# Reordering of the layer-1 matmuls, row fetches, products and rectifiers across the PE, ACT and DVE streams in the steady step and the last step

A Trainium2 kernel in raw Bass, reviewed for correctness before it was run.

## The reference

~~~python
import numpy as np
import jax
import jax.numpy as jnp
def _softmax(x, axis=-1):
    return jax.nn.softmax(x, axis=axis)
def _gelu(x):
    return jax.nn.gelu(x, approximate=True)
def _silu(x):
    return jax.nn.silu(x)
def _sigmoid(x):
    return jax.nn.sigmoid(x)
def _layernorm(x, axis=-1, eps=1e-05):
    m = jnp.mean(x, axis=axis, keepdims=True)
    v = jnp.var(x, axis=axis, keepdims=True)
    return (x - m) / jnp.sqrt(v + eps)
def _scatter_add(tgt, idx, src, axis=0):
    return tgt.at[idx].add(src)
def _segment_sum(src, seg, n):
    return jax.ops.segment_sum(src, seg, n)
kernel_name = 'mk_dlrm_tower_d1_rec_r8_5e5980'
def setup_inputs(seed: int=0):
    np.random.seed(seed)
    _w = jnp.asarray
    def _rec_inputs():
        import jax
        import jax.numpy as jnp
        _tk = jax.random.key(seed)
        ids = jnp.stack([jax.random.randint(jax.random.fold_in(_tk, 200 + f), (2048,), 0, v, jnp.int32) for f, v in enumerate([1000, 1250, 12500, 125000, 1000, 1000, 12500, 1250, 1000, 12500, 12500, 12500, 1250, 1000, 12500, 1250, 12500, 1000, 12500, 1250, 1250, 1250, 1250, 1000, 1250, 1000])], axis=1)
        tbl_0 = 0.05 * jax.random.normal(jax.random.fold_in(_tk, 500 + 0), (1000, 128), jnp.float32)
        tbl_1 = 0.05 * jax.random.normal(jax.random.fold_in(_tk, 500 + 1), (1250, 128), jnp.float32)
        tbl_2 = 0.05 * jax.random.normal(jax.random.fold_in(_tk, 500 + 2), (12500, 128), jnp.float32)
        tbl_3 = 0.05 * jax.random.normal(jax.random.fold_in(_tk, 500 + 3), (125000, 128), jnp.float32)
        tbl_4 = 0.05 * jax.random.normal(jax.random.fold_in(_tk, 500 + 4), (1000, 128), jnp.float32)
        tbl_5 = 0.05 * jax.random.normal(jax.random.fold_in(_tk, 500 + 5), (1000, 128), jnp.float32)
        tbl_6 = 0.05 * jax.random.normal(jax.random.fold_in(_tk, 500 + 6), (12500, 128), jnp.float32)
        tbl_7 = 0.05 * jax.random.normal(jax.random.fold_in(_tk, 500 + 7), (1250, 128), jnp.float32)
        tbl_8 = 0.05 * jax.random.normal(jax.random.fold_in(_tk, 500 + 8), (1000, 128), jnp.float32)
        tbl_9 = 0.05 * jax.random.normal(jax.random.fold_in(_tk, 500 + 9), (12500, 128), jnp.float32)
        tbl_10 = 0.05 * jax.random.normal(jax.random.fold_in(_tk, 500 + 10), (12500, 128), jnp.float32)
        tbl_11 = 0.05 * jax.random.normal(jax.random.fold_in(_tk, 500 + 11), (12500, 128), jnp.float32)
        tbl_12 = 0.05 * jax.random.normal(jax.random.fold_in(_tk, 500 + 12), (1250, 128), jnp.float32)
        tbl_13 = 0.05 * jax.random.normal(jax.random.fold_in(_tk, 500 + 13), (1000, 128), jnp.float32)
        tbl_14 = 0.05 * jax.random.normal(jax.random.fold_in(_tk, 500 + 14), (12500, 128), jnp.float32)
        tbl_15 = 0.05 * jax.random.normal(jax.random.fold_in(_tk, 500 + 15), (1250, 128), jnp.float32)
        tbl_16 = 0.05 * jax.random.normal(jax.random.fold_in(_tk, 500 + 16), (12500, 128), jnp.float32)
        tbl_17 = 0.05 * jax.random.normal(jax.random.fold_in(_tk, 500 + 17), (1000, 128), jnp.float32)
        tbl_18 = 0.05 * jax.random.normal(jax.random.fold_in(_tk, 500 + 18), (12500, 128), jnp.float32)
        tbl_19 = 0.05 * jax.random.normal(jax.random.fold_in(_tk, 500 + 19), (1250, 128), jnp.float32)
        tbl_20 = 0.05 * jax.random.normal(jax.random.fold_in(_tk, 500 + 20), (1250, 128), jnp.float32)
        tbl_21 = 0.05 * jax.random.normal(jax.random.fold_in(_tk, 500 + 21), (1250, 128), jnp.float32)
        tbl_22 = 0.05 * jax.random.normal(jax.random.fold_in(_tk, 500 + 22), (1250, 128), jnp.float32)
        tbl_23 = 0.05 * jax.random.normal(jax.random.fold_in(_tk, 500 + 23), (1000, 128), jnp.float32)
        tbl_24 = 0.05 * jax.random.normal(jax.random.fold_in(_tk, 500 + 24), (1250, 128), jnp.float32)
        tbl_25 = 0.05 * jax.random.normal(jax.random.fold_in(_tk, 500 + 25), (1000, 128), jnp.float32)
        _rk = jax.random.fold_in(_tk, 7)
        r_dense_features = -0.000520686 + 1.00062 * jax.random.normal(jax.random.fold_in(_rk, 101), (2048, 128), jnp.float32)
        W_top1 = 0.0405887 * jax.random.normal(jax.random.fold_in(_tk, 801), (607, 512), jnp.float32)
        W_top2 = 0.0441942 * jax.random.normal(jax.random.fold_in(_tk, 802), (512, 256), jnp.float32)
        W_top3 = 0.0625 * jax.random.normal(jax.random.fold_in(_tk, 803), (256, 1), jnp.float32)
        b_top1 = jnp.zeros((512,), jnp.float32)
        b_top2 = jnp.zeros((256,), jnp.float32)
        return (r_dense_features, ids, tbl_0, tbl_1, tbl_2, tbl_3, tbl_4, tbl_5, tbl_6, tbl_7, tbl_8, tbl_9, tbl_10, tbl_11, tbl_12, tbl_13, tbl_14, tbl_15, tbl_16, tbl_17, tbl_18, tbl_19, tbl_20, tbl_21, tbl_22, tbl_23, tbl_24, tbl_25, W_top1, b_top1, W_top2, b_top2, W_top3)
    r_dense_features, ids, tbl_0, tbl_1, tbl_2, tbl_3, tbl_4, tbl_5, tbl_6, tbl_7, tbl_8, tbl_9, tbl_10, tbl_11, tbl_12, tbl_13, tbl_14, tbl_15, tbl_16, tbl_17, tbl_18, tbl_19, tbl_20, tbl_21, tbl_22, tbl_23, tbl_24, tbl_25, W_top1, b_top1, W_top2, b_top2, W_top3 = _rec_inputs()
    def _L0_rec_setup():
        import jax, jax.numpy as jnp
        import numpy as np
        F = 26
        N = F + 1
        _TRIU_I, _TRIU_J = np.triu_indices(N, k=1)
        key = jax.random.key(seed)
        k1, k2 = jax.random.split(key)
        B, D = (2048, 128)
        dense_features = jax.random.normal(k1, (B, D), dtype=jnp.float32)
        sparse_features = jax.random.normal(k2, (B, F, D), dtype=jnp.float32)
        return {'dense_features': dense_features, 'sparse_features': sparse_features}
    _L0_rec_all = _L0_rec_setup()
    _L0_rec_in = {k: v for k, v in _L0_rec_all.items() if k in ()}
    del _L0_rec_all
    return {'r_dense_features': r_dense_features, 'ids': ids, 'tbl_0': tbl_0, 'tbl_1': tbl_1, 'tbl_2': tbl_2, 'tbl_3': tbl_3, 'tbl_4': tbl_4, 'tbl_5': tbl_5, 'tbl_6': tbl_6, 'tbl_7': tbl_7, 'tbl_8': tbl_8, 'tbl_9': tbl_9, 'tbl_10': tbl_10, 'tbl_11': tbl_11, 'tbl_12': tbl_12, 'tbl_13': tbl_13, 'tbl_14': tbl_14, 'tbl_15': tbl_15, 'tbl_16': tbl_16, 'tbl_17': tbl_17, 'tbl_18': tbl_18, 'tbl_19': tbl_19, 'tbl_20': tbl_20, 'tbl_21': tbl_21, 'tbl_22': tbl_22, 'tbl_23': tbl_23, 'tbl_24': tbl_24, 'tbl_25': tbl_25, 'W_top1': W_top1, 'b_top1': b_top1, 'W_top2': W_top2, 'b_top2': b_top2, 'W_top3': W_top3}
def reference(r_dense_features, ids, tbl_0, tbl_1, tbl_2, tbl_3, tbl_4, tbl_5, tbl_6, tbl_7, tbl_8, tbl_9, tbl_10, tbl_11, tbl_12, tbl_13, tbl_14, tbl_15, tbl_16, tbl_17, tbl_18, tbl_19, tbl_20, tbl_21, tbl_22, tbl_23, tbl_24, tbl_25, W_top1, b_top1, W_top2, b_top2, W_top3):
    import jax
    import jax.numpy as jnp
    def _L0_rec_ref(dense_features, sparse_features):
        import jax, jax.numpy as jnp
        import numpy as np
        F = 26
        N = F + 1
        _TRIU_I, _TRIU_J = np.triu_indices(N, k=1)
        combined = jnp.concatenate([dense_features[:, None, :], sparse_features], axis=1)
        interactions = jnp.einsum('bnd,bmd->bnm', combined, combined)
        interactions_flat = interactions[:, _TRIU_I, _TRIU_J]
        return jnp.concatenate([dense_features, interactions_flat], axis=1)
    e = jnp.stack([tbl_0[ids[:, 0]], tbl_1[ids[:, 1]], tbl_2[ids[:, 2]], tbl_3[ids[:, 3]], tbl_4[ids[:, 4]], tbl_5[ids[:, 5]], tbl_6[ids[:, 6]], tbl_7[ids[:, 7]], tbl_8[ids[:, 8]], tbl_9[ids[:, 9]], tbl_10[ids[:, 10]], tbl_11[ids[:, 11]], tbl_12[ids[:, 12]], tbl_13[ids[:, 13]], tbl_14[ids[:, 14]], tbl_15[ids[:, 15]], tbl_16[ids[:, 16]], tbl_17[ids[:, 17]], tbl_18[ids[:, 18]], tbl_19[ids[:, 19]], tbl_20[ids[:, 20]], tbl_21[ids[:, 21]], tbl_22[ids[:, 22]], tbl_23[ids[:, 23]], tbl_24[ids[:, 24]], tbl_25[ids[:, 25]]], axis=1)
    z = _L0_rec_ref(r_dense_features, e)
    z = z.reshape(z.shape[0], -1)
    h = jnp.concatenate([z, r_dense_features], axis=1)
    h = jnp.maximum(h @ W_top1 + b_top1, 0.0)
    h = jnp.maximum(h @ W_top2 + b_top2, 0.0)
    y = h @ W_top3
    return y
_drawn_inputs = setup_inputs
def setup_inputs(seed=0):
    import zlib
    import numpy as np
    out = dict(_drawn_inputs(seed))
    spreads = {'b_top1': (0.0, 0.1), 'b_top2': (0.0, 0.1)}
    factors = {}
    for name, (base, spread) in spreads.items():
        noise = np.random.default_rng([zlib.crc32(name.encode()), seed]).standard_normal(out[name].shape)
        drawn = base * np.exp(spread * noise) if base else spread * noise
        out[name] = jnp.asarray(drawn.astype(out[name].dtype))
    for name, factor in factors.items():
        out[name] = (out[name] * factor).astype(out[name].dtype)
    return out
~~~

## The kernel before

This version passed the check below.

~~~python
from contextlib import ExitStack
import concourse.bass as bass
from concourse import mybir
P = 128
ALU = mybir.AluOpType
ACT = mybir.ActivationFunctionType
F32 = mybir.dt.float32
I32 = mybir.dt.int32
F16 = mybir.dt.float16
U32 = mybir.dt.uint32
F32R = mybir.dt.float32r
SPREAD = (5, 6, 9, 24, 26)
def dlrm_tower(nc, dense, ids, tables, w1, w1_laid, b1, w2, b2, w3, out):
    B, D = dense.shape
    F = len(tables)
    N = F + 1
    H1, H2 = w1.shape[1], w2.shape[1]
    M1, M2 = H1 // P, H2 // P
    L2 = M1 * M2
    PAIRS = N * (N - 1) // 2
    R = 2 * P
    ROUNDS = B // R
    assert D == P and B % (2 * R) == 0 and w1.shape[0] == 2 * D + PAIRS
    PASSES = ROUNDS // 2
    Q = 4
    QS = P // Q
    J = N - 1
    JG = -(-J // Q)
    jcount = [min(JG, J - g * JG) for g in range(Q)]
    HALF = QS // 2
    ACT_Q = 3
    NA, ND = ACT_Q * Q + 1, (Q - ACT_Q) * Q
    rest = [f for f in range(N) if f not in SPREAD]
    groups = []
    for f in rest:
        g = groups[-1] if groups else None
        if g and len(g) < 4 and (len(g) == 1 or f - g[-1] == g[1] - g[0]):
            g.append(f)
        else:
            groups.append([f])
    NG = len(groups)
    X = len(SPREAD)
    V = tables[SPREAD[0] - 1].shape[0]
    KT = 8
    KP = V // KT
    assert V == KP * KT and KP <= P and all(tables[f - 1].shape[0] == V for f in SPREAD)
    KH = KT // 2
    EARLY = 3
    IN_LAYER1, IN_LAYER2, IN_TILE, AFTER = [0], [1], list(range(2, X - 2)), [X - 2, X - 1]
    with ExitStack() as ctx:
        def sb(name, shape, dt=F32):
            return ctx.enter_context(nc.sbuf_tensor(name, shape, dt))
        def ps(name, shape):
            return ctx.enter_context(nc.psum_tensor(name, shape, F32))
        def sem(name):
            return ctx.enter_context(nc.semaphore(name))
        ident = sb("ident", [P, P])
        ones = sb("ones", [P, P])
        idx = [sb(f"idx{v}", [P, F], I32) for v in range(4)]
        rows = [sb(f"rows{u}", [P, len(rest), D]) for u in range(2)]
        vecs = [sb(f"vecs{s}", [P, 2, P, N]) for s in range(2)]
        inter = sb("inter", [P, JG + 1, P])
        x_hi = sb("x_hi", [P, JG + 1, R], F32R)
        x_lo = sb("x_lo", [P, JG + 1, R], F32R)
        w_hi = sb("w_hi", [P, JG + 1, H1], F32R)
        w_lo = sb("w_lo", [P, JG + 1, H1], F32R)
        w2_sb = sb("w2_sb", [P, M1, H2])
        w3_sb = sb("w3_sb", [P, M2])
        b1_sb = sb("b1_sb", [P, M1])
        b2_sb = sb("b2_sb", [P, M2])
        h1_sb = sb("h1_sb", [P, M1, R])
        h2_sb = sb("h2_sb", [P, M2, R])
        y_sb = sb("y_sb", [P, B // P])
        y_rows = sb("y_rows", [B // P, P])
        ids_all = h1_sb[:, 0:2, :].rearrange("p m r -> p (m r)")[:, 0:B // P * F].bitcast(I32).rearrange(
            "p (t f) -> p t f", f=F)
        w_dense2 = sb("w_dense2", [P, H1])
        ids_f = w_dense2[:, 0:B // P * X].rearrange("p (t k) -> p t k", k=X)
        ids_t = sb("ids_t", [X, B], F16)
        pick_f = inter[0:X, 0:X, :]
        pick = sb("pick", [X, X, P], F16)
        row_of_i = sb("row_of_i", [P, KT], I32)
        row_of = sb("row_of", [P, KT])
        stage = [sb(f"stage{s}", [P, KT * D]) for s in range(2)]
        WP = KT * D // H1
        N_PIECES = X + (JG + 1) // WP
        assert KT * D % H1 == 0 and (JG + 1) % WP == 0
        t_hi = sb("t_hi", [P, X, KT, D], F32R)
        t_lo = sb("t_lo", [P, X, KT, D], F32R)
        def piece(n, hi):
            if n < X:
                return (t_hi if hi else t_lo)[0:KP, n].rearrange("p t d -> p (t d)")
            a = (n - X) * WP
            return (w_hi if hi else w_lo)[:, a:a + WP, :].rearrange("p j n -> p (j n)")
        def staged_piece(n):
            return stage[n % 2][0:KP] if n < X else stage[n % 2][:]
        onehot = [sb(f"onehot{h}", [P, KH, R], F32R) for h in range(2)]
        vec_ps = [ps(f"vec_ps{k}", [P, 512]) for k in range(2)]
        dots_ps = ps("dots_ps", [P, 2, 512])
        h1_ps = ps("h1_ps", [P, M1 // 2, R])
        h2_ps = ps("h2_ps", [P, M2, R])
        ids_ps = ps("ids_ps", [P, 512])
        fetch_ps = ps("fetch_ps", [P, 512])
        ones_set = sem("ones_set")
        ident_made = sem("ident_made")
        picks_zero = sem("picks_zero")
        picks_made = sem("picks_made")
        picks_cast = sem("picks_cast")
        rows_counted = sem("rows_counted")
        rows_cast = sem("rows_cast")
        ids_in = sem("ids_in")
        ids_cast = sem("ids_cast")
        ids_turned = sem("ids_turned")
        ids_ready = sem("ids_ready")
        staged = [sem(f"staged{s}") for s in range(2)]
        hi_made = sem("hi_made")
        lo_made = sem("lo_made")
        pads_zero = sem("pads_zero")
        dense_w_in = sem("dense_w_in")
        mlp_w_in = sem("mlp_w_in")
        dense_w_sum = sem("dense_w_sum")
        x_hi_made = sem("x_hi_made")
        x_lo_made = sem("x_lo_made")
        idx_in = [sem(f"idx_in{v}") for v in range(4)]
        dense_in = [sem(f"dense_in{u}") for u in range(2)]
        gathered = [[sem(f"gathered{u}_{k}") for k in range(NG)] for u in range(2)]
        tiles_begun = sem("tiles_begun")
        transposed = sem("transposed")
        vecs_by_act = sem("vecs_by_act")
        vecs_by_dve = sem("vecs_by_dve")
        ids_spread = sem("ids_spread")
        compared = sem("compared")
        onehot_used = sem("onehot_used")
        fetched = sem("fetched")
        dots_done = sem("dots_done")
        inter_by_act = sem("inter_by_act")
        inter_by_dve = sem("inter_by_dve")
        h1_done = sem("h1_done")
        relu1_done = sem("relu1_done")
        h2_done = sem("h2_done")
        relu2_done = sem("relu2_done")
        y_done = sem("y_done")
        y_kept = sem("y_kept")
        y_turned = sem("y_turned")
        y_ready = sem("y_ready")
        out_written = sem("out_written")
        def groups_of(tiles):
            return (tiles + 2) * NG
        def number(i, r, k):
            return i * (2 * X) + (r + 1) * X + k
        def passes(eng, step, last_step):
            step((0, 0), None)
            with eng.Fori(0, PASSES - 1) as i:
                step((i, 1), (i, 0))
                step((i + 1, 0), (i, 1))
            last_step(PASSES - 1)
        def columns(i, r):
            if isinstance(i, int) and i == PASSES - 1 and r > 0:
                return slice((r - 1) * P, r * P)
            return slice(0, R)
        def h1_half(half, spare):
            return fetch_ps[:].rearrange("p (m r) -> p m r", r=R) if spare and half else h1_ps
        block = ctx.enter_context(nc.Block())
        @block.sync
        def _(sp):
            def load_idx(i, v):
                sp.dma_start(idx[v][:], ids[bass.ds(i * (4 * P) + v * P, P), :]).then_inc(idx_in[v], 16)
            def load_dense(i, v):
                u = v % 2
                sp.dma_start(rows[u][:, 0, :], dense[bass.ds(i * (4 * P) + v * P, P), :]).then_inc(dense_in[u], 16)
            load_idx(0, 0)
            sp.dma_start(ids_all, ids.rearrange("(t p) f -> p t f", p=P)).then_inc(ids_in, 16)
            for v in range(1, 4):
                load_idx(0, v)
            for v in range(2):
                load_dense(0, v)
            for n in range(N_PIECES):
                if n == X:
                    sp.wait_ge(ids_turned, 4)
                    sp.dma_start(w_dense2[:], w1[D + PAIRS:2 * D + PAIRS, :]).then_inc(dense_w_in, 16)
                if n >= 2:
                    sp.wait_ge(hi_made, n - 1)
                    sp.wait_ge(lo_made, n - 1)
                if n < X:
                    src = tables[SPREAD[n] - 1].rearrange("(p t) d -> p (t d)", t=KT)
                else:
                    src = w1_laid[:, (n - X) * WP * H1:(n - X + 1) * WP * H1]
                sp.dma_start(staged_piece(n), src).then_inc(staged[n % 2], 16)
                if n == 1:
                    with nc.allow_non_contiguous_dma(reason="a few hundred numbers, once"):
                        sp.dma_start(b1_sb[:], b1.rearrange("(m p) -> p m", p=P)).then_inc(mlp_w_in, 16)
                        sp.dma_start(b2_sb[:], b2.rearrange("(m p) -> p m", p=P)).then_inc(mlp_w_in, 16)
                        sp.dma_start(w3_sb[:], w3.rearrange("(m p) o -> p (m o)", p=P)).then_inc(mlp_w_in, 16)
                    sp.dma_start(w2_sb[:], w2.rearrange("(m p) n -> p m n", p=P)).then_inc(mlp_w_in, 16)
            def refill(i, v, more):
                sp.wait_ge(transposed, i * (4 * NG) + groups_of(v + 1))
                load_dense(*((i, v + 2) if v < 2 else (i + 1, v - 2)))
                if more:
                    load_idx(i + 1, v)
            with sp.Fori(0, PASSES - 1) as i:
                for v in range(4):
                    refill(i, v, True)
            for v in range(2):
                refill(PASSES - 1, v, False)
            sp.wait_ge(y_ready, 1)
            sp.dma_start(out.rearrange("(t p) o -> t (p o)", p=P), y_rows[:]).then_inc(out_written, 16)
            sp.wait_ge(out_written, 16)
        @block.gpsimd
        def _(pool):
            def gather_tile(v):
                for k, group in enumerate(groups):
                    for f in group:
                        if f:
                            nc.gpsimd.indirect_dma_start(
                                out=rows[v % 2][:, rest.index(f), :], out_offset=None, in_=tables[f - 1][:, :],
                                in_offset=bass.IndirectOffsetOnAxis(ap=idx[v][:, f - 1:f].bitcast(U32), axis=0),
                            ).then_inc(gathered[v % 2][k], 16)
            pool.iota(row_of_i[:], pattern=[[1, KT]], base=0, channel_multiplier=KT).then_inc(rows_counted, 1)
            pool.memset(ones[:], 1.0).then_inc(ones_set, 1)
            pool.memset(pick_f, 0.0).then_inc(picks_zero, 1)
            pool.wait_ge(ones_set, 1)
            pool.affine_select(out=ident[:], in_=ones[:], compare_op=ALU.is_equal, fill=0.0, base=0,
                               pattern=[[-1, P]], channel_multiplier=1).then_inc(ident_made, 1)
            pool.wait_ge(picks_zero, 1)
            pool.affine_select(out=pick_f, in_=pick_f, compare_op=ALU.not_equal, fill=1.0, base=0,
                               pattern=[[-1, X], [0, P]], channel_multiplier=1).then_inc(picks_made, 1)
            with pool.Fori(0, PASSES) as i:
                for v in range(4):
                    pool.wait_ge(idx_in[v], i * 16 + 16)
                    pool.wait_ge(transposed, i * (4 * NG) + groups_of(v - 1))
                    pool.sem_inc(tiles_begun, 1)
                    gather_tile(v)
        @block.tensor
        def _(pe):
            def transpose_rows(i, v, ks=range(NG), after=lambda k: None):
                u = v % 2
                for k in ks:
                    group = groups[k]
                    kk = v * NG + k
                    n_gathers = len([f for f in group if f])
                    pe.wait_ge(gathered[u][k], i * (32 * n_gathers) + (v // 2 + 1) * 16 * n_gathers)
                    if k == 0:
                        pe.wait_ge(dense_in[u], i * 32 + (v // 2 + 1) * 16)
                    freed = vecs_by_dve if kk % 2 else vecs_by_act
                    pe.wait_ge(freed, i * (2 * NG) + kk // 2 + 1)
                    for s, f in enumerate(group):
                        last = pe.transpose(vec_ps[kk % 2][:, s * P:(s + 1) * P], rows[u][:, rest.index(f), :],
                                            ident[:])
                    last.then_inc(transposed, 1)
                    after(k)
            def dots(i, v):
                end = (v + 1) * NG
                vs = vecs[v // 2][:, v % 2]
                pe.wait_ge(vecs_by_act, i * (2 * NG) + (end + 1) // 2 + 1)
                pe.wait_ge(vecs_by_dve, i * (2 * NG) + end // 2 + 1)
                if v % 2 == 0:
                    pe.wait_ge(fetched, i * (2 * X) + (v // 2 + 1) * X)
                if not (isinstance(i, int) and i == 0 and v == 0):
                    pe.wait_ge(inter_by_act, i * (4 * NA) + v * NA)
                    pe.wait_ge(inter_by_dve, i * (4 * ND) + v * ND)
                for b in range(P):
                    q, n = b // QS, b % QS
                    o = (n % HALF) * J
                    last = pe.matmul(dots_ps[q * 32:q * 32 + N, n // HALF, o:o + J], vs[:, b, :],
                                     vs[:, b, 1:N], start=True, stop=True)
                    if n == QS - 1:
                        last.then_inc(dots_done, 1)
            def spread_ids(round_, k):
                pe.matmul(ids_ps[:, 0:R], pick[:, k, :], ids_t[:, bass.ds(round_ * R, R)],
                          start=True, stop=True).then_inc(ids_spread, 1)
            def fetch(k, m, for_round, halves=(0, 1)):
                for h in halves:
                    if h == 0:
                        pe.wait_ge(compared, m * 2 + 2)
                        if not (isinstance(m, int) and m == 0):
                            pe.wait_ge(fetched, m)
                    for t in range(KH):
                        for part in (t_hi, t_lo):
                            last = pe.matmul(fetch_ps[:, 0:R], part[0:KP, k, h * KH + t, :], onehot[h][0:KP, t, :],
                                             start=(h == 0 and t == 0 and part is t_hi),
                                             stop=(h == 1 and t == KH - 1 and part is t_lo))
                    last.then_inc(onehot_used, 1)
                    if h == 0 and k < X - 1:
                        spread_ids(for_round, k + 1)
            def fetch_items(i, r, ks, halves=(0, 1)):
                for k in ks:
                    fetch(k, number(i, r, k), i * 2 + r + 1, halves)
            def layer1(i, r, half):
                cols = columns(i, r)
                spare = isinstance(i, int) and i == PASSES - 1
                if half == 0:
                    pe.wait_ge(lo_made, N_PIECES)
                    tiles = i * 4 + (r + 1) * 2 if cols == slice(0, R) else i * 4 + r + 2
                    pe.wait_ge(x_hi_made, tiles)
                    pe.wait_ge(y_kept, i * 2 + r + 1)
                elif spare:
                    pe.wait_ge(fetched, ROUNDS * X)
                else:
                    pe.wait_ge(relu1_done, i * (2 * M1) + r * M1 + M1 // 2)
                bank = h1_half(half, spare)
                for m in range(M1 // 2):
                    c0 = (half * (M1 // 2) + m) * P
                    for jj in range(JG + 1):
                        w_h, w_l = w_hi[:, jj, c0:c0 + P], w_lo[:, jj, c0:c0 + P]
                        pe.matmul(bank[:, m, cols], w_h, x_hi[:, jj, cols], start=(jj == 0), stop=False)
                        pe.matmul(bank[:, m, cols], w_l, x_hi[:, jj, cols], start=False, stop=False)
                    if half == 0 and m == 0:
                        pe.wait_ge(x_lo_made, tiles)
                    for jj in range(JG + 1):
                        last = pe.matmul(bank[:, m, cols], w_hi[:, jj, c0:c0 + P], x_lo[:, jj, cols],
                                         start=False, stop=(jj == JG))
                last.then_inc(h1_done, 1)
            def layer2(i, r, some):
                cols = columns(i, r)
                for n in some:
                    m, k = n // M1, n % M1
                    if n == 0:
                        pe.wait_ge(relu1_done, i * (2 * M1) + (r + 1) * M1)
                    last = pe.matmul(h2_ps[:, m, cols], w2_sb[:, k, m * P:(m + 1) * P],
                                     h1_sb[:, k, cols], start=(k == 0), stop=(k == M1 - 1))
                    if n == L2 - 1:
                        last.then_inc(h2_done, 1)
            def layer3(i, r):
                pe.wait_ge(relu2_done, i * (2 * M2) + (r + 1) * M2)
                cols = columns(i, r)
                for t in range(cols.start // P, cols.stop // P):
                    for k in range(M2):
                        last = pe.matmul(h1_ps[:, 0, t:t + 1], h2_sb[:, k, t * P:(t + 1) * P], w3_sb[:, k:k + 1],
                                         start=(k == 0), stop=(k == M2 - 1))
                last.then_inc(y_done, 1)
            pe.sem_inc(transposed, groups_of(0))
            pe.wait_ge(ident_made, 1)
            pe.wait_ge(ids_cast, X)
            for n, bank in enumerate((vec_ps[0], vec_ps[1], ids_ps, fetch_ps)):
                for t in range(4):
                    last = pe.transpose(bank[0:X, t * P:(t + 1) * P], ids_f[:, 4 * n + t, :], ident[:])
                last.then_inc(ids_turned, 1)
            pe.wait_ge(ids_ready, 4)
            pe.wait_ge(picks_cast, 1)
            def fetch_first(items_):
                for k in items_:
                    pe.wait_ge(hi_made, k + 1)
                    pe.wait_ge(lo_made, k + 1)
                    fetch(k, k, 0)
            def with_layer2(i, r):
                return lambda k: layer2(i, r, range(k * L2 // NG, (k + 1) * L2 // NG))
            def with_items(i, r):
                halves = [(k, h) for k in IN_TILE for h in range(2)]
                def after(k):
                    for item, h in halves[k * len(halves) // (NG - 1):(k + 1) * len(halves) // (NG - 1)]:
                        fetch_items(i, r, [item], [h])
                return after
            def step(now, prev):
                i, r = now
                v = r * 2
                if prev:
                    spread_ids(i * 2 + r + 1, 0)
                    layer1(*prev, 0)
                    fetch_items(i, r, IN_LAYER1)
                    layer1(*prev, 1)
                    transpose_rows(i, v, after=with_layer2(*prev))
                    fetch_items(i, r, IN_LAYER2)
                    layer3(*prev)
                else:
                    spread_ids(0, 0)
                    fetch_first(range(EARLY))
                    transpose_rows(i, v)
                    fetch_first(range(EARLY, X))
                    spread_ids(1, 0)
                    fetch_items(i, r, IN_LAYER1 + IN_LAYER2)
                dots(i, v)
                transpose_rows(i, v + 1, after=with_items(i, r))
                dots(i, v + 1)
                fetch_items(i, r, AFTER)
            def last_step(i):
                layer1(i, 0, 0)
                layer1(i, 0, 1)
                transpose_rows(i, 2, after=with_layer2(i, 0))
                layer3(i, 0)
                dots(i, 2)
                transpose_rows(i, 3, range(2))
                layer1(i, 1, 0)
                transpose_rows(i, 3, range(2, 4))
                layer1(i, 1, 1)
                transpose_rows(i, 3, range(4, NG), after=lambda k: layer2(
                    i, 1, range((k - 4) * L2 // (NG - 4), (k - 3) * L2 // (NG - 4))))
                layer3(i, 1)
                dots(i, 3)
                layer1(i, 2, 0)
                layer1(i, 2, 1)
                layer2(i, 2, range(L2))
                layer3(i, 2)
            pe.wait_ge(mlp_w_in, 64)
            passes(pe, step, last_step)
            pe.wait_ge(y_kept, ROUNDS + 2)
            pe.transpose(h2_ps[0:B // P, 0, 0:P], y_sb[:], ident[:]).then_inc(y_turned, 1)
        def copy_vecs(eng, copy, i, v, k, done):
            kk = v * NG + k
            group = groups[k]
            n = len(group)
            step = group[1] - group[0] if n > 1 else 1
            eng.wait_ge(transposed, i * (4 * NG) + groups_of(0) + kk + 1)
            copy(vecs[v // 2][:, v % 2, :, group[0]:group[-1] + 1:step].rearrange("p b f -> p f b"),
                 vec_ps[kk % 2][:, 0:n * P].rearrange("p (f b) -> p f b", f=n)).then_inc(done, 1)
        def copy_inter(copy, q, g, done):
            n = jcount[g]
            src = dots_ps[q * 32:q * 32 + N, :, 0:HALF * J].rearrange(
                "p h (s j) -> p j h s", j=J)[:, g * JG:g * JG + n]
            dst = inter[g * 32:g * 32 + N, 0:n, q * QS:(q + 1) * QS].rearrange("p j (h s) -> p j h s", h=2)
            copy(dst, src).then_inc(done, 1)
        @block.scalar
        def _(act):
            def copy_fetched(slot, k, m):
                act.wait_ge(onehot_used, m * 2 + 2)
                nc.scalar.copy(vecs[slot][:, :, :, SPREAD[k]],
                               fetch_ps[:, 0:R].rearrange("p (t b) -> p t b", t=2)).then_inc(fetched, 1)
            def copy_items(i, r, ks):
                for k in ks:
                    copy_fetched((r + 1) % 2, k, number(i, r, k))
            act.sem_inc(vecs_by_act, 1)
            def split(n):
                act.wait_ge(staged[n % 2], 16 * (n // 2 + 1))
                if n == N_PIECES - 1:
                    act.wait_ge(dense_w_sum, 1)
                nc.scalar.copy(piece(n, True), staged_piece(n)).then_inc(hi_made, 1)
            for n in range(X + 2):
                if n < X:
                    split(n)
                if 2 <= n < EARLY + 2:
                    copy_fetched(0, n - 2, n - 2)
            def take_vectors(i, v, ks=range(NG)):
                for k in ks:
                    if (v * NG + k) % 2 == 0:
                        copy_vecs(act, nc.scalar.copy, i, v, k, vecs_by_act)
            def take_products(i, v):
                if not (isinstance(i, int) and i == 0 and v == 0):
                    act.wait_ge(x_lo_made, i * 4 + v)
                for q in range(ACT_Q):
                    act.wait_ge(dots_done, i * (4 * Q) + v * Q + q + 1)
                    for g in range(Q):
                        copy_inter(nc.scalar.copy, q, g, inter_by_act)
                nc.scalar.copy(inter[:, JG, :], vecs[v // 2][:, v % 2, :, 0]).then_inc(inter_by_act, 1)
            def split_input(i, v):
                act.wait_ge(inter_by_act, i * (4 * NA) + (v + 1) * NA)
                act.wait_ge(inter_by_dve, i * (4 * ND) + (v + 1) * ND)
                nc.scalar.copy(x_hi[:, :, (v % 2) * P:(v % 2 + 1) * P], inter[:]).then_inc(x_hi_made, 1)
            def rectify(i, r, what):
                cols = columns(i, r)
                if what < 2:
                    act.wait_ge(h1_done, i * 4 + r * 2 + what + 1)
                    bank = h1_half(what, isinstance(i, int) and i == PASSES - 1)
                    for m in range(M1 // 2):
                        k = what * (M1 // 2) + m
                        nc.scalar.activation(h1_sb[:, k, cols], bank[:, m, cols], ACT.Relu,
                                             bias=b1_sb[:, k:k + 1]).then_inc(relu1_done, 1)
                else:
                    act.wait_ge(h2_done, i * 2 + r + 1)
                    for m in range(M2):
                        nc.scalar.activation(h2_sb[:, m, cols], h2_ps[:, m, cols], ACT.Relu,
                                             bias=b2_sb[:, m:m + 1]).then_inc(relu2_done, 1)
            def step(now, prev):
                i, r = now
                v = r * 2
                if prev:
                    rectify(*prev, 0)
                    copy_items(i, r, IN_LAYER1)
                    rectify(*prev, 1)
                    take_vectors(i, v)
                    rectify(*prev, 2)
                    copy_items(i, r, IN_LAYER2)
                else:
                    take_vectors(i, v)
                    for k in range(EARLY, X):
                        copy_fetched(0, k, k)
                    copy_items(i, r, IN_LAYER1 + IN_LAYER2)
                take_products(i, v)
                split_input(i, v)
                if not prev:
                    for n in range(X, N_PIECES):
                        split(n)
                take_vectors(i, v + 1)
                copy_items(i, r, IN_TILE)
                take_products(i, v + 1)
                split_input(i, v + 1)
                copy_items(i, r, AFTER)
            def last_step(i):
                rectify(i, 0, 0)
                rectify(i, 0, 1)
                take_vectors(i, 2)
                rectify(i, 0, 2)
                take_products(i, 2)
                split_input(i, 2)
                take_vectors(i, 3, range(2))
                rectify(i, 1, 0)
                take_vectors(i, 3, range(2, 4))
                rectify(i, 1, 1)
                take_vectors(i, 3, range(4, NG))
                rectify(i, 1, 2)
                take_products(i, 3)
                split_input(i, 3)
                for what in range(3):
                    rectify(i, 2, what)
            act.wait_ge(mlp_w_in, 64)
            act.wait_ge(pads_zero, 1)
            passes(act, step, last_step)
        @block.vector
        def _(dve):
            def compare(m):
                dve.wait_ge(ids_spread, m + 1)
                for h in range(2):
                    if not (isinstance(m, int) and m == 0):
                        dve.wait_ge(onehot_used, m * 2 - 1 + h)
                    dve.tensor_tensor(
                        onehot[h][0:KP], ids_ps[0:KP, 0:R].rearrange("p (o r) -> p o r", o=1).to_broadcast([KP, KH, R]),
                        row_of[0:KP, h * KH:(h + 1) * KH].rearrange("p (t o) -> p t o", o=1).to_broadcast([KP, KH, R]),
                        ALU.is_equal).then_inc(compared, 1)
            def compare_after(i, r, ks):
                for k in ks:
                    if k < X - 1:
                        compare(number(i, r, k + 1))
            dve.sem_inc(vecs_by_dve, 1)
            dve.sem_inc(y_kept, 1)
            dve.wait_ge(ids_in, 16)
            for k, f in enumerate(SPREAD):
                dve.tensor_copy(ids_f[:, :, k], ids_all[:, :, f - 1]).then_inc(ids_cast, 1)
            dve.wait_ge(rows_counted, 1)
            dve.tensor_copy(row_of[:], row_of_i[:]).then_inc(rows_cast, 1)
            dve.wait_ge(picks_made, 1)
            dve.tensor_copy(pick[:], pick_f).then_inc(picks_cast, 1)
            for n, bank in enumerate((vec_ps[0], vec_ps[1], ids_ps, fetch_ps)):
                dve.wait_ge(ids_turned, n + 1)
                dve.tensor_copy(ids_t[:, n * 512:(n + 1) * 512], bank[0:X, :]).then_inc(ids_ready, 1)
            dve.wait_ge(rows_cast, 1)
            dve.wait_ge(picks_cast, 1)
            dve.memset(inter[:], 0.0).then_inc(pads_zero, 1)
            def split(n):
                dve.wait_ge(hi_made, n + 1)
                dve.tensor_tensor(piece(n, False), staged_piece(n), piece(n, True).bitcast(F32),
                                  ALU.subtract).then_inc(lo_made, 1)
            for k in range(X):
                split(k)
                if k < EARLY:
                    compare(k)
            def split_weights():
                for n in range(X, N_PIECES):
                    if n == N_PIECES - 1:
                        dve.wait_ge(dense_w_in, 16)
                        dve.wait_ge(staged[n % 2], 16 * (n // 2 + 1))
                        dense_part = stage[n % 2][:, (WP - 1) * H1:WP * H1]
                        dve.tensor_tensor(dense_part, dense_part, w_dense2[:], ALU.add).then_inc(dense_w_sum, 1)
                    split(n)
            def take_vectors(i, v, ks=range(NG)):
                for k in ks:
                    if (v * NG + k) % 2 == 1:
                        copy_vecs(dve, dve.tensor_copy, i, v, k, vecs_by_dve)
            def take_products(i, v):
                if not (isinstance(i, int) and i == 0 and v == 0):
                    dve.wait_ge(x_lo_made, i * 4 + v)
                for q in range(ACT_Q, Q):
                    dve.wait_ge(dots_done, i * (4 * Q) + v * Q + q + 1)
                    for g in range(Q):
                        copy_inter(dve.tensor_copy, q, g, inter_by_dve)
            def split_input(i, v):
                dve.wait_ge(x_hi_made, i * 4 + v + 1)
                mine = slice((v % 2) * P, (v % 2 + 1) * P)
                dve.tensor_tensor(x_lo[:, :, mine], inter[:], x_hi[:, :, mine].bitcast(F32),
                                  ALU.subtract).then_inc(x_lo_made, 1)
            def keep_y(i, r):
                dve.wait_ge(y_done, i * 2 + r + 1)
                cols = columns(i, r)
                a, n = cols.start // P, (cols.stop - cols.start) // P
                at = i * 4 + r * 2 if n > 1 else i * 4 + 2 + a
                dve.tensor_copy(y_sb[:, bass.ds(at, n)], h1_ps[:, 0, a:a + n]).then_inc(y_kept, 1)
            def step(now, prev):
                i, r = now
                v = r * 2
                if prev:
                    compare(number(i, r, 0))
                    compare_after(i, r, IN_LAYER1)
                    take_vectors(i, v)
                    compare_after(i, r, IN_LAYER2)
                    keep_y(*prev)
                else:
                    take_vectors(i, v)
                    for m in range(EARLY, X + 1):
                        compare(m)
                    compare_after(i, r, IN_LAYER1 + IN_LAYER2)
                take_products(i, v)
                split_input(i, v)
                if not prev:
                    split_weights()
                take_vectors(i, v + 1)
                compare_after(i, r, IN_TILE)
                take_products(i, v + 1)
                split_input(i, v + 1)
                compare_after(i, r, AFTER)
            def last_step(i):
                take_vectors(i, 2)
                keep_y(i, 0)
                take_products(i, 2)
                split_input(i, 2)
                take_vectors(i, 3)
                keep_y(i, 1)
                take_products(i, 3)
                split_input(i, 3)
                keep_y(i, 2)
            passes(dve, step, last_step)
            dve.wait_ge(y_turned, 1)
            dve.tensor_copy(y_rows[:], h2_ps[0:B // P, 0, 0:P]).then_inc(y_ready, 1)
TABLES = [f"tbl_{f}" for f in range(26)]
INPUTS = ["r_dense_features", "ids", *TABLES, "W_top1", "b_top1", "W_top2", "b_top2", "W_top3"]
def lay_out_w1(w1):
    import numpy as np
    n, d, quadrants = 27, 128, 4
    places = -(-(n - 1) // quadrants)
    laid = np.zeros((128, places + 1, w1.shape[1]), w1.dtype)
    for i in range(n - 1):
        for j in range(i + 1, n):
            g, jj = divmod(j - 1, places)
            laid[32 * g + i, jj] = w1[d + i * n - i * (i + 1) // 2 + j - i - 1]
    laid[:, places] = w1[:d]
    return laid.reshape(128, -1)
def kernel(**inputs):
    import numpy as np
    import concourse.bacc as bacc
    from concourse.bass_utils import run_bass_kernel_spmd
    nc = bacc.Bacc("TRN2", target_bir_lowering=False, num_devices=1)
    given = {name: np.ascontiguousarray(inputs[name]) for name in INPUTS}
    given["W_top1_laid"] = lay_out_w1(given["W_top1"])
    arrays, aps = {}, {}
    for name, a in given.items():
        arrays[f"in_{name}"] = a
        aps[name] = nc.dram_tensor(f"in_{name}", a.shape, mybir.dt.from_np(a.dtype), kind="ExternalInput").ap()
    batch = aps["r_dense_features"].shape[0]
    out = nc.dram_tensor("out", (batch, 1), F32, kind="ExternalOutput").ap()
    dlrm_tower(nc, aps["r_dense_features"], aps["ids"], [aps[t] for t in TABLES], aps["W_top1"],
               aps["W_top1_laid"], aps["b_top1"], aps["W_top2"], aps["b_top2"], aps["W_top3"], out)
    r = run_bass_kernel_spmd(nc, [arrays], core_ids=[0])
    return r.results[0]["out"]
~~~

## The change

The change spreads the first half of layer 1 of the previous round between the transposes of the current tile, eight matmuls after each group but the first, so that the PE works while ACT and DVE empty the transpose banks. The second half of layer 1 moves behind the first tile's dots, and layer 2 is spread over the second tile's transposes. The five one-hot fetches are placed singly at fixed points of the step. The ACT and DVE streams are rearranged to match, with DVE's low-part split of a tile delayed until after the next tile's vectors.

~~~diff
--- before.py
+++ after.py
@@ -45,9 +45,11 @@
     KP = V // KT
     assert V == KP * KT and KP <= P and all(tables[f - 1].shape[0] == V for f in SPREAD)
     KH = KT // 2
     EARLY = 3
-    IN_LAYER1, IN_LAYER2, IN_TILE, AFTER = [0], [1], list(range(2, X - 2)), [X - 2, X - 1]
+    ITEM_AFTER = 4
+    assert X == 5
+    L1 = M1 // 2 * 3 * (JG + 1)
     with ExitStack() as ctx:
         def sb(name, shape, dt=F32):
             return ctx.enter_context(nc.sbuf_tensor(name, shape, dt))
         def ps(name, shape):
@@ -284,33 +286,34 @@
                         spread_ids(for_round, k + 1)
             def fetch_items(i, r, ks, halves=(0, 1)):
                 for k in ks:
                     fetch(k, number(i, r, k), i * 2 + r + 1, halves)
-            def layer1(i, r, half):
+            def layer1(i, r, half, some=range(L1)):
                 cols = columns(i, r)
                 spare = isinstance(i, int) and i == PASSES - 1
-                if half == 0:
-                    pe.wait_ge(lo_made, N_PIECES)
-                    tiles = i * 4 + (r + 1) * 2 if cols == slice(0, R) else i * 4 + r + 2
-                    pe.wait_ge(x_hi_made, tiles)
-                    pe.wait_ge(y_kept, i * 2 + r + 1)
-                elif spare:
-                    pe.wait_ge(fetched, ROUNDS * X)
-                else:
-                    pe.wait_ge(relu1_done, i * (2 * M1) + r * M1 + M1 // 2)
+                tiles = i * 4 + (r + 1) * 2 if cols == slice(0, R) else i * 4 + r + 2
                 bank = h1_half(half, spare)
-                for m in range(M1 // 2):
+                for n in some:
+                    m, at = divmod(n, 3 * (JG + 1))
                     c0 = (half * (M1 // 2) + m) * P
-                    for jj in range(JG + 1):
-                        w_h, w_l = w_hi[:, jj, c0:c0 + P], w_lo[:, jj, c0:c0 + P]
-                        pe.matmul(bank[:, m, cols], w_h, x_hi[:, jj, cols], start=(jj == 0), stop=False)
-                        pe.matmul(bank[:, m, cols], w_l, x_hi[:, jj, cols], start=False, stop=False)
-                    if half == 0 and m == 0:
+                    if n == 0 and half == 0:
+                        pe.wait_ge(lo_made, N_PIECES)
+                        pe.wait_ge(x_hi_made, tiles)
+                        pe.wait_ge(y_kept, i * 2 + r + 1)
+                    elif n == 0 and spare:
+                        pe.wait_ge(fetched, ROUNDS * X)
+                    elif n == 0:
+                        pe.wait_ge(relu1_done, i * (2 * M1) + r * M1 + M1 // 2)
+                    if n == 2 * (JG + 1) and half == 0:
                         pe.wait_ge(x_lo_made, tiles)
-                    for jj in range(JG + 1):
-                        last = pe.matmul(bank[:, m, cols], w_hi[:, jj, c0:c0 + P], x_lo[:, jj, cols],
-                                         start=False, stop=(jj == JG))
-                last.then_inc(h1_done, 1)
+                    if at < 2 * (JG + 1):
+                        jj, w, x = at // 2, (w_hi, w_lo)[at % 2], x_hi
+                    else:
+                        jj, w, x = at - 2 * (JG + 1), w_hi, x_lo
+                    last = pe.matmul(bank[:, m, cols], w[:, jj, c0:c0 + P], x[:, jj, cols],
+                                     start=(at == 0), stop=(at == 3 * (JG + 1) - 1))
+                    if n == L1 - 1:
+                        last.then_inc(h1_done, 1)
             def layer2(i, r, some):
                 cols = columns(i, r)
                 for n in some:
                     m, k = n // M1, n % M1
@@ -341,45 +344,46 @@
                 for k in items_:
                     pe.wait_ge(hi_made, k + 1)
                     pe.wait_ge(lo_made, k + 1)
                     fetch(k, k, 0)
-            def with_layer2(i, r):
-                return lambda k: layer2(i, r, range(k * L2 // NG, (k + 1) * L2 // NG))
-            def with_items(i, r):
-                halves = [(k, h) for k in IN_TILE for h in range(2)]
-                def after(k):
-                    for item, h in halves[k * len(halves) // (NG - 1):(k + 1) * len(halves) // (NG - 1)]:
-                        fetch_items(i, r, [item], [h])
-                return after
+            def shares(k, n):
+                return range((k - 1) * n // (NG - 1), k * n // (NG - 1)) if k else range(0)
             def step(now, prev):
                 i, r = now
                 v = r * 2
                 if prev:
                     spread_ids(i * 2 + r + 1, 0)
-                    layer1(*prev, 0)
-                    fetch_items(i, r, IN_LAYER1)
+                    def with_layer1(k):
+                        layer1(*prev, 0, shares(k, L1))
+                        if k == ITEM_AFTER:
+                            fetch_items(i, r, [0])
+                    transpose_rows(i, v, after=with_layer1)
+                    fetch_items(i, r, [1])
+                    dots(i, v)
                     layer1(*prev, 1)
-                    transpose_rows(i, v, after=with_layer2(*prev))
-                    fetch_items(i, r, IN_LAYER2)
+                    fetch_items(i, r, [2])
+                    transpose_rows(i, v + 1, after=lambda k: layer2(*prev, shares(k, L2)))
+                    fetch_items(i, r, [3])
                     layer3(*prev)
                 else:
                     spread_ids(0, 0)
                     fetch_first(range(EARLY))
                     transpose_rows(i, v)
                     fetch_first(range(EARLY, X))
                     spread_ids(1, 0)
-                    fetch_items(i, r, IN_LAYER1 + IN_LAYER2)
-                dots(i, v)
-                transpose_rows(i, v + 1, after=with_items(i, r))
+                    fetch_items(i, r, [0, 1])
+                    dots(i, v)
+                    transpose_rows(i, v + 1)
+                    fetch_items(i, r, [2, 3])
                 dots(i, v + 1)
-                fetch_items(i, r, AFTER)
+                fetch_items(i, r, [4])
             def last_step(i):
-                layer1(i, 0, 0)
+                transpose_rows(i, 2, after=lambda k: layer1(i, 0, 0, shares(k, L1)))
+                dots(i, 2)
                 layer1(i, 0, 1)
-                transpose_rows(i, 2, after=with_layer2(i, 0))
+                transpose_rows(i, 3, range(2))
+                layer2(i, 0, range(L2))
                 layer3(i, 0)
-                dots(i, 2)
-                transpose_rows(i, 3, range(2))
                 layer1(i, 1, 0)
                 transpose_rows(i, 3, range(2, 4))
                 layer1(i, 1, 1)
                 transpose_rows(i, 3, range(4, NG), after=lambda k: layer2(
@@ -460,38 +464,43 @@
                                              bias=b2_sb[:, m:m + 1]).then_inc(relu2_done, 1)
             def step(now, prev):
                 i, r = now
                 v = r * 2
-                if prev:
+                take_vectors(i, v)
+                if prev:
+                    copy_items(i, r, [0])
                     rectify(*prev, 0)
-                    copy_items(i, r, IN_LAYER1)
-                    rectify(*prev, 1)
-                    take_vectors(i, v)
-                    rectify(*prev, 2)
-                    copy_items(i, r, IN_LAYER2)
+                    copy_items(i, r, [1])
                 else:
-                    take_vectors(i, v)
                     for k in range(EARLY, X):
                         copy_fetched(0, k, k)
-                    copy_items(i, r, IN_LAYER1 + IN_LAYER2)
+                    copy_items(i, r, [0, 1])
                 take_products(i, v)
+                if prev:
+                    rectify(*prev, 1)
                 split_input(i, v)
-                if not prev:
+                if prev:
+                    copy_items(i, r, [2])
+                else:
                     for n in range(X, N_PIECES):
                         split(n)
                 take_vectors(i, v + 1)
-                copy_items(i, r, IN_TILE)
+                if prev:
+                    rectify(*prev, 2)
+                    copy_items(i, r, [3])
+                else:
+                    copy_items(i, r, [2, 3])
                 take_products(i, v + 1)
                 split_input(i, v + 1)
-                copy_items(i, r, AFTER)
+                copy_items(i, r, [4])
             def last_step(i):
+                take_vectors(i, 2)
                 rectify(i, 0, 0)
+                take_products(i, 2)
                 rectify(i, 0, 1)
-                take_vectors(i, 2)
-                rectify(i, 0, 2)
-                take_products(i, 2)
                 split_input(i, 2)
                 take_vectors(i, 3, range(2))
+                rectify(i, 0, 2)
                 rectify(i, 1, 0)
                 take_vectors(i, 3, range(2, 4))
                 rectify(i, 1, 1)
                 take_vectors(i, 3, range(4, NG))
@@ -504,21 +513,18 @@
             act.wait_ge(pads_zero, 1)
             passes(act, step, last_step)
         @block.vector
         def _(dve):
-            def compare(m):
-                dve.wait_ge(ids_spread, m + 1)
-                for h in range(2):
+            def compare(m, halves=(0, 1)):
+                for h in halves:
+                    if h == 0:
+                        dve.wait_ge(ids_spread, m + 1)
                     if not (isinstance(m, int) and m == 0):
                         dve.wait_ge(onehot_used, m * 2 - 1 + h)
                     dve.tensor_tensor(
                         onehot[h][0:KP], ids_ps[0:KP, 0:R].rearrange("p (o r) -> p o r", o=1).to_broadcast([KP, KH, R]),
                         row_of[0:KP, h * KH:(h + 1) * KH].rearrange("p (t o) -> p t o", o=1).to_broadcast([KP, KH, R]),
                         ALU.is_equal).then_inc(compared, 1)
-            def compare_after(i, r, ks):
-                for k in ks:
-                    if k < X - 1:
-                        compare(number(i, r, k + 1))
             dve.sem_inc(vecs_by_dve, 1)
             dve.sem_inc(y_kept, 1)
             dve.wait_ge(ids_in, 16)
             for k, f in enumerate(SPREAD):
@@ -574,33 +580,39 @@
             def step(now, prev):
                 i, r = now
                 v = r * 2
                 if prev:
-                    compare(number(i, r, 0))
-                    compare_after(i, r, IN_LAYER1)
-                    take_vectors(i, v)
-                    compare_after(i, r, IN_LAYER2)
-                    keep_y(*prev)
+                    take_vectors(i, v, range(0, 2))
+                    compare(number(i, r, 0), [0])
+                    take_vectors(i, v, range(2, 4))
+                    compare(number(i, r, 0), [1])
+                    take_vectors(i, v, range(4, NG))
+                    compare(number(i, r, 1))
+                    compare(number(i, r, 2))
                 else:
                     take_vectors(i, v)
-                    for m in range(EARLY, X + 1):
+                    for m in range(EARLY, X + 3):
                         compare(m)
-                    compare_after(i, r, IN_LAYER1 + IN_LAYER2)
                 take_products(i, v)
-                split_input(i, v)
                 if not prev:
+                    split_input(i, v)
                     split_weights()
                 take_vectors(i, v + 1)
-                compare_after(i, r, IN_TILE)
+                compare(number(i, r, 3))
+                if prev:
+                    split_input(i, v)
+                compare(number(i, r, 4))
+                if prev:
+                    keep_y(*prev)
                 take_products(i, v + 1)
                 split_input(i, v + 1)
-                compare_after(i, r, AFTER)
             def last_step(i):
                 take_vectors(i, 2)
+                take_products(i, 2)
+                take_vectors(i, 3, range(2))
+                split_input(i, 2)
                 keep_y(i, 0)
-                take_products(i, 2)
-                split_input(i, 2)
-                take_vectors(i, 3)
+                take_vectors(i, 3, range(2, NG))
                 keep_y(i, 1)
                 take_products(i, 3)
                 split_input(i, 3)
                 keep_y(i, 2)
~~~

## The check

The check is the build for the chip, then a run in the instruction-level simulator with its race detector on. The run must end, and the outputs must be finite and agree with the reference within bounds. The ways it can end:

A. it passes
B. a data race: two accesses to the same memory (SBUF, PSUM or DRAM) that nothing orders, a PSUM bank conflict among them
C. a semaphore race: a wait that different increments can meet, or an increment or clear that is not ordered with a wait and can change what the wait sees
D. deadlock or hang: instructions wait on each other for ever, whether the build finds the cycle, the simulator stops, or the run times out
E. NaN or inf turns up in an output or on the way
F. wrong values: finite, but they differ from the reference by more than the check allows
G. a read of memory that was never written or still holds another tile's data, or an access out of bounds
H. the build refuses the kernel: no space, an operand or instruction that the hardware rules do not allow, or a check of the builder such as low-precision accumulation
I. the chip stops the program with an error

## The review, before the run

Constants: NG=7, JG+1=8, L1=48, L2=8, X=5, NA=13, ND=4, PASSES=4.

**Index rewrite of `layer1`.** `divmod(n, 24)` gives m in 0..1. Positions 0..15 alternate w_hi and w_lo over jj 0..7 with x_hi; 16..23 are w_hi with x_lo. Start is at 0 and stop at 23, the same order as before. `shares(k, 48)` yields nothing for k=0, then six runs of 8. `shares(k, 8)` covers 0..7 once. `h1_done` rises only at n=47.

**Open accumulation groups.** By the Trainium skill's PSUM page, a start clears the written bits of its whole bank in the quadrants written. Between shares of layer 1 (h1_ps) only vec_ps, ids_ps and fetch_ps are written. Between shares of layer 2 (h2_ps) only vec_ps is written. Safe.

**x_hi / x_lo reuse, the place that deserves the least trust.** Layer 1 of the previous round now runs inside the current step. ACT overwrites x_hi in `split_input(i, v)` only after `rectify(*prev, 1)`, which waits on `h1_done` of the second half. DVE's x_lo write waits on `x_hi_made`, so it follows transitively. The last step keeps `rectify(i, 0, 1)` before `split_input(i, 2)`.

**inter.** DVE's `split_input(i, v)` is delayed past `take_vectors(i, v + 1)` and `compare(number(i, r, 3))`. ACT's next `take_products` waits `x_lo_made >= i*4+v+1`, and DVE's own next one, later in its stream, has the same wait. Nothing overwrites inter early.

**h1_ps.** Half 1 waits `relu1_done` for half 0. Layer 3 follows layer 2's wait on all four rectifiers. The next layer 1 waits `y_kept`: 1 plus the earlier rounds. In the last step the waits are 7, 8 and 9, each met by the preceding `keep_y`; the final wait of 10 equals 1+9.

**fetch_ps as spare bank.** `layer1(3,0,1)` waits `fetched >= 40`. Later spare uses are behind layer 2's `relu1_done` waits of 28 and 32, so ACT has finished reading.

**Fetch chain.** `fetch` waits both compare halves and `fetched >= m` before writing fetch_ps. Each next id spread follows the wait on the current compare, so ids_ps is free. Splitting `compare` into two calls keeps the `ids_spread` wait on half 0, earlier on the same engine. Step zero compares 3..7, then 8 and 9, matching fetches 3,4,5,6 before the dots, then 7,8, then 9.

**vecs.** Next-round columns go to the other slot, after the previous round's dots in PE order. Item 4's copy may now overlap DVE's first vector copies into the same slot, but the feature columns are disjoint and dots waits for both.

**Deadlock trace, steady step.**
- For item 0 after k=4, DVE needs only vectors 1 and 3, already transposed.
- ACT takes k=0,2,4,6, then copies item 0, which releases fetch 1. Fetch 1 lets DVE compare item 2 before its products.
- ACT's `rectify(*prev, 0)` precedes its products, so half 1 can start after dots.
- ACT's `split_input` needs DVE's products, which DVE has done before it takes the next vectors.
- Compare 3 needs only fetch 2. Compare 4 needs fetch 3, which needs item 2's copy; all are earlier in their streams.
- Layer 3 waits for `rectify(*prev, 2)`, which ACT does before copying item 3.

**Deadlock trace, last step.** PE transposes groups 0 and 1 of tile 3 before layer 2; ACT takes k=1 before `rectify(i, 0, 2)`. DVE takes k=0, splits tile 2, then keeps y, which releases `layer1(3,1,0)`. No cycle.

**h1_sb and h2_sb.** Each overwrite waits on a matmul result issued after the old readers in PE order.

**Build and names.** No use of the deleted lists or `compare_after` remains; allocations are unchanged. Numerics and summation order are unchanged.

Chances: A 90%, B 4%, C 1%, D 2%, E 0.5%, F 1%, G 0.5%, H 1%, I 0%.

Forecast: A

## The result

The version passed the check.

## Why

The version passed, and the kernel before also passed. No run with a part left out is shown, so which lines were necessary is argued from the code. Every slip below is not run.

**x_hi and x_lo against layer 1.** This was the riskiest move. The second half of the previous round's layer 1 now comes after `dots(i, v)`, while ACT is about to overwrite `x_hi` with the new tile. ACT runs `rectify(*prev, 1)` before `split_input(i, v)`. That rectifier waits on `h1_done`, which rises only at `if n == L1 - 1:`, so PE's reads are finished. DVE's write of `x_lo` waits on `x_hi_made` and is ordered through it. With those two ACT calls swapped, the copy would wait only on `inter_by_act` and `inter_by_dve`. These follow from dots that PE issues before layer 1's second half, so nothing would order the write after the reads.

**inter against the delayed low part.** DVE now takes the next tile's vectors and compares item 3 before `split_input(i, v)`. `inter` stays intact because ACT's next `take_products` waits `act.wait_ge(x_lo_made, i * 4 + v)` with v one higher, and DVE's own, later in its stream, has the same wait. Had DVE's `take_products(i, v + 1)` been put ahead of that split, it would wait on an increment that its own stream issues afterwards: a deadlock.

**PSUM accumulation over interleaved shares.** `h1_ps` is [P, 2, 256] in fp32, which is exactly one 2 KiB bank, so both column groups share it. The Trainium skill's PSUM page says that a start clears the written bits over the whole bank in the quadrants written. `divmod(n, 3 * (JG + 1))` finishes group m=0 at n=23 before n=24 starts m=1. The other matmuls and transposes between the shares go to `vec_ps`, `fetch_ps` and `ids_ps`. Layer 2 likewise runs n 0 to 3 before 4 to 7 in `h2_ps`. An order that alternated m within the first half would let the second start make the first sum overwrite itself.

**Item 0 inside the transposes.** PE fetches it after group 4, and `fetch` waits for both compare halves. In steady steps v is even, so DVE owns the odd groups. Its second compare half comes after group 3, which PE has already transposed. With `ITEM_AFTER` at 2, DVE would wait for group 3 ahead of that compare, while PE would wait for the compare ahead of group 3: a deadlock.

**One-hot and ids chain.** Step zero compares 3 to 7, then 8 and 9. PE fetches 3 to 6 before the first dots, 7 and 8 after the second tile's transposes, and 9 after the second dots. Each compare waits for its spread, issued by the fetch before it or, for a round's first item, by a separate `spread_ids` call, and `fetch` waits `fetched` at m before it reuses `fetch_ps`.

**h1_ps and the last step.** `y_kept` starts at 1 and six steps raise it to 7. The last step's layer 1 waits are 7, 8 and 9, and the final wait is 10. `fetch_ps` becomes the spare bank only after `fetched` reaches 40.

The evidence does not settle whether the new order is faster, since no timing is shown.

## On a chip

The pass covers the simulator's model and its race detector, so the real timing of the interleaved PE, ACT and DVE streams and any speed gain are not run on a chip. The Trainium skill's PSUM page says that a group whose written bits are cleared by another gives wrong numbers with no error, so a chip run should still be compared with the reference. That the interleaving keeps the groups apart rests on the code.

## The review in hindsight

The forecast was right. The deciding step was the paragraph on `x_hi` and `x_lo`: it found that ACT reaches `split_input(i, v)` "only after `rectify(*prev, 1)`, which waits on `h1_done` of the second half", and carried that order over to DVE through `x_hi_made`. The steady-step deadlock trace also checked that item 0 after k=4 needs only vectors 1 and 3 from DVE, which that placement needs.

One step was thinner than its verdict. The paragraph on open groups ends in "Safe" after listing which other banks are written between shares. It does not say that the two column groups of `h1_ps` share a single bank, so the second group's start clears the bits of the first. That is harmless only because n=23 closes the first group before n=24. The review had the `divmod` ranges and could have said so in a line.

## What to carry to other kernels

When a block of work is moved later in one engine's stream, list the buffers it reads and find, for each, the wait that now holds back the next writer; here one rectifier placed before the split does it. When an accumulation is cut into shares, check that every start in the same PSUM bank and quadrants comes after the earlier group's last matmul, since a start clears the written bits of the whole bank there. When a wait is placed inside a loop over transposes, check that the engine expected to answer needs no group that comes later in that loop before it can answer.
